# A change to a kernel

A Trainium2 kernel in raw Bass. Each change is traced through the code before it is run; then its result is given, and at the end why.

## The inputs

From the reference program:

~~~python
kernel_name = 'mk_seq_postln_d1_jaxref_r8_c134c4'
~~~

The reference program's inputs, by name, type and shape:

~~~text
L0_attn_x: float32 [4, 512, 256]
L0_attn_w_q: float32 [256, 2048]
L0_attn_b_q: float32 [2048]
L0_attn_w_down: float32 [256, 64]
L0_attn_b_down: float32 [64]
L0_attn_w_up: float32 [64, 1024]
L0_attn_b_up: float32 [1024]
L0_attn_w_o: float32 [2048, 256]
L0_attn_b_o: float32 [256]
L0_attn_qn_w: float32 [128]
L0_attn_kn_w: float32 [128]
L0_attn_gate_w: float32 [16, 128, 128]
L0_attn_gate_b: float32 [16, 128]
L0_ffn_w1: float32 [1024, 256]
L0_ffn_b1: float32 [1024]
L0_ffn_w2: float32 [256, 1024]
L0_ffn_b2: float32 [256]
~~~

## The kernel

This version passes the check below. Parts that the changes do not touch are left out, as marked.

~~~python
from contextlib import ExitStack
import numpy as np
import concourse.bass as bass
from concourse import mybir
F32 = mybir.dt.float32
F32R = mybir.dt.float32r
BF16 = mybir.dt.bfloat16
ALU = mybir.AluOpType
ACT = mybir.ActivationFunctionType
AX_X = mybir.AxisListType.X
P = 128
B, T, DIM = 4, 512, 256
HEADS, HD = 16, 128
NKV = 4
GROUP = HEADS // NKV
LATENT = 64
TOPK = 64
SEL_DIM = 64
SOFTCAP = 30.0
# ... lines 20 to 23 left out
NT = T // P
KD = DIM // P
NF = DFF // P
NQ = HEADS * HD
NK = NKV * HD
# ... lines 29 to 33 left out
CW = sum(PIECE)
BIG = 1.0e5
MASKED = -1.0e30
TAKEN = -3.0e38
ROUNDS = TOPK // 8
ORDER = [64 * a + 2 * i + c for a in range(2) for c in range(2) for i in range(32)]
PARTNER = [64 * a + 2 * i + 1 - c for a in range(2) for c in range(2) for i in range(32)]
C_DIST, C_CAUSAL, C_EYE, C_OFFDIAG = 0, CW, CW + P, CW + 2 * P
C_END = CW + 3 * P
# ... lines 43 to 45 left out
def constants():
# ... lines 47 to 55 left out
    trig = np.stack([c, s]).reshape(2, NT, P, HD).transpose(2, 0, 1, 3).astype(np.float32)
    key = np.arange(P)[:, None]
    for kt in range(NT):
# ... lines 59 to 64 left out
def layer_program(nc, x, w_q, w_down, w_up, w_o, gate_w, w1, w2, biases, gate_b, b_down, b1,
# ... lines 66 to 70 left out
    with ExitStack() as ctx:
        def sb(name, shape, dt=F32):
            return ctx.enter_context(nc.sbuf_tensor(name, shape, dt))
        def sem(name):
            return ctx.enter_context(nc.semaphore(name))
        wqh = sb("wq_hi", [P, KD, NQ], F32R)
        wql = sb("wq_lo", [P, KD, NQ], F32R)
# ... lines 78 to 90 stand in the diff
        pr = sb("probs", [P, 2, CW])
        sq = sb("squares", [P, NK + HD])
        t1 = sb("rot_cos", [P, NK + HD])
        t2 = sb("rot_sin", [P, NK + HD])
        qn = sb("rotated", [P, NK + HD])
        yn = sb("y_T", [P, T])
        yq = sb("y_rows", [P, NT, HD])
        gt = sb("gate_tanh", [P, T])
        yg = sb("y_gated", [P, T])
        r1 = sb("residual", [P, B * NT, DIM])
        con = sb("constants", [P, C_END])
        rope = sb("rope_tables", [P, 4, NT, HD])
        brow = sb("bias_rows", [64, NQ + 2 * DIM], F32R)
        onesr = sb("ones_r", [64, P], F32R)
        fw = sb("small_weights_r", [P, 4096], F32R)
        identb = sb("ident_bf16", [P, P], BF16)
        gb = sb("gate_bias_half", [P, HEADS])
        bd = sb("b_down", [P, 1])
        b1s = sb("b1", [P, NF])
        ssq = sb("sum_squares", [P, 8])
# ... lines 111 to 119 left out
        onesq = sb("ones_square", [P, P])
        ident = con[:, C_EYE:C_OFFDIAG]
        stage = r1[:, :, :].rearrange("p a d -> p (a d)")
        prf = pr[:, :, :].rearrange("p a c -> p (a c)")
        up_in = prf[:, 0:2 * NK]
        down_in = prf[:, 2 * NK:2 * NK + KD * P].rearrange("p (k n) -> p k n", k=KD)
        xin = prf[:, CW:CW + NT * DIM].rearrange("p (j d) -> p j d", j=NT)
        braw = wo[0:1, :, :].rearrange("p a d -> p (a d)")
        wA, wB = fw[:, 0:2 * NK], fw[:, 2 * NK:4 * NK]
        latA, latB = fw[:, 4 * NK:4 * NK + T], fw[:, 4 * NK + T:4 * NK + 2 * T]
        wdr = fw[:, 4 * NK + 2 * T:4 * NK + 2 * T + 2 * KD * P].rearrange("p (a k n) -> p a k n", a=2, k=KD)
# ... lines 131 to 136 stand in the diff
        w2q = wql[:, 1, :].rearrange("p (k n) -> p k n", k=NF)
        wscr = nselT[:, :, :].rearrange("p k t -> p (k t)")
        trig_in = qT_flat[:, 0:2 * NT * HD].rearrange("p (c j d) -> p c j d", c=2, j=NT)
        x1 = work[:, :, :].rearrange("p a (c d) -> p (a c) d", d=DIM)
        hr = wqh[:, 0, :].rearrange("p (a c t) -> p a c t", a=2, c=2)
        gw_flat = gw[:, :, :].rearrange("p h e -> p (h e)")
        r2 = gw_flat[:, 0:NT * DIM].rearrange("p (j d) -> p j d", j=NT)
        ffn_y = gw_flat[:, NT * DIM:].rearrange("p (j d) -> p j d", j=NT)
        ps = ctx.enter_context(nc.psum_tensor("psum", [P, 8, 512], F32))
        sc_ps = ps[:, 0:3, :].rearrange("p a b -> p (a b)")
        z_ps, x_ps = ps[:, 3, :], ps[:, 4, :]
        y_ps = ps[:, 5, 0:(NT - 1) * (HD + 1)].rearrange("p (j d) -> p j d", j=NT - 1)
        y3_ps = ps[:, 2, PIECE[2]:PIECE[2] + HD + 1]
# ... lines 150 to 155 stand in the diff
        gw_in = sem("gw_in")
        r1_in = sem("r1_in")
        x_in = sem("x_in")
        wq_split = sem("wq_split")
        setup_act = sem("setup_act")
# ... lines 161 to 167 stand in the diff
        lat_mm = sem("lat_mm")
        latf_done = sem("latf_done")
        latB_done = sem("latB_done")
        latA_link = sem("latA_link")
        latA_done = sem("latA_done")
        k_mm = sem("k_mm")
        v_mm = sem("v_mm")
        q0_mm = sem("q0_mm")
        ksq_done = sem("ksq_done")
        kss_done = sem("kss_done")
        kt1_done = sem("kt1_done")
        kt2_done = sem("kt2_done")
        v_ev = sem("v_ev")
        krope_link = sem("krope_link")
        kn_done = sem("kn_done")
        ktr_done = sem("ktr_done")
        ktr_ev = sem("ktr_ev")
        s_mm = sem("s_mm")
        s_ev = sem("s_ev")
        xs_out = sem("xs_out")
        small_split = sem("small_split")
# ... lines 189 to 209 left out
        gt_done = sem("gt_done")
# ... lines 211 to 213 left out
        topk_link = sem("topk_link")
        ns_done = sem("ns_done")
        mt_done = sem("mt_done")
        mc_done = sem("mc_done")
# ... lines 218 to 251 left out
        s_out = [sem(f"s_out{i}") for i in range(2)]
        block = ctx.enter_context(nc.Block())
        def batches(eng, body, split_last):
            n = B - 1 if split_last else B
            body(0, False)
            with eng.Fori(1, n) as b:
                body(b, False)
            if split_last:
                body(B - 1, True)
        def heads_view(ap, h):
            return ap.rearrange("p (h d) -> p h d", h=h)
        def blocks_view(ap, h, c):
            return ap.rearrange("p (h a c i) -> p h a c i", h=h, a=2, c=2)[:, :, :, c, :]
        def table_blocks(which, j, c, h):
            v = rope[:, which, j, :].rearrange("p (a c i) -> p a c i", a=2, c=2)[:, :, c, :]
# ... lines 267 to 309 stand in the diff
                sp.wait_ge(ktr_ev, b * NT + NT)
                sp.dma_start(ks[bass.ds(b, 1)].rearrange("a p g t -> p (a g) t"), kT[:]).then_inc(ks_out, 16)
            def load_s(b, qt):
                w = P * (qt + 1)
                sp.dma_start(work[:, qt % 2, 0:w],
                             ss[bass.ds(b, 1), qt, :, 0:w].rearrange("a p t -> (a p) t")).then_inc(s_in[qt % 2], 16)
            batches(sp, keys, True)
            def load_x(b, j):
                sp.dma_start(xh[:, :, P * j:P * (j + 1)].bitcast(F32),
                             xs[bass.ds(b, 1), :, 0, :, P * j:P * (j + 1)].rearrange("a p k t -> p (a k) t")).then_inc(xT_in[j], 16)
                sp.dma_start(xl[:, :, P * j:P * (j + 1)].bitcast(F32),
                             xs[bass.ds(b, 1), :, 1, :, P * j:P * (j + 1)].rearrange("a p k t -> p (a k) t")).then_inc(xT_in[j], 16)
            def load_k(b, g):
                sp.dma_start(kT[:, g, :], ks[bass.ds(b, 1), :, g].rearrange("a p t -> (a p) t")).then_inc(kT_in[g], 16)
# ... lines 324 to 329 stand in the diff
            sp.wait_ge(vs_out, 16 * B)
            sp.wait_ge(ks_out, 16 * B)
            for j in range(NT):
                load_x(0, j)
            load_k(0, 0)
            load_v(0, 0)
# ... lines 336 to 349 stand in the diff
                n = b * STEPS
                sp.wait_ge(ns_done, b * NT + 3)
                load_s(b + 1, 0)
                sp.wait_ge(ns_done, b * NT + 4)
                load_s(b + 1, 1)
                sp.wait_ge(sc_done, n + 4)
                load_k(b + 1, 0)
                sp.wait_ge(ns_done, b * NT + NT + 1)
# ... lines 358 to 360 left out
                sp.wait_ge(ns_done, b * NT + NT + 2)
# ... lines 362 to 389 left out
        def _(pe):
            def mm(o, lhsT, rhs, start, stop):
                return pe.matmul(o, lhsT, rhs, start=start, stop=stop, skip_group_check=True)
            def project(o, cols, j, bias_cols):
                tok = slice(P * j, P * (j + 1))
                for k in range(KD):
                    mm(o, xh[:, k, tok], wqh[:, k, cols], k == 0, False)
# ... lines 397 to 450 stand in the diff
                pe.wait_ge(qT_done, b * STEPS + GROUP * (g + 1))
                pe.wait_ge(kT_in[g], b * 16 + 16)
                pe.wait_ge(th_done, n)
                if not (isinstance(n, int) and n < 2):
                    pe.wait_ge(yq_done, n - 1)
                for kt in range(NT):
# ... lines 457 to 472 left out
            def query(b, s, m_):
# ... lines 474 to 478 left out
                cols = slice(GROUP * HD * u, GROUP * HD * (u + 1))
# ... lines 480 to 508 left out
            def gate(b, s, last):
# ... lines 510 to 512 left out
                mm(z_ps, gw[:, s, :], yn[:], True, True).then_inc(gate_done, 1)
            def turn_mask(tile, qt, evacs):
                pe.wait_ge(ns_done, tile + 1)
# ... lines 516 to 533 stand in the diff
                    if s + 1 < STEPS:
                        scores(b, s + 1)
                    elif not last:
                        scores(b + 1, 0)
                    if s in TURN_AT and not last:
                        turn_mask(b * NT + NT + TURN_AT[s], TURN_AT[s], n + LEAD - 1)
# ... lines 540 to 570 left out
            def ffn(b, last):
                pe.wait_ge(fxlo_done, b * KD + KD)
                for f in range(NF + 1):
# ... lines 574 to 587 left out
                    if f:
                        pe.wait_ge(hlo_done, i)
                        for j in range(NT):
                            for part in range(2):
                                m = mm(ps[:, 4 + j // 2, DIM * (j % 2):DIM * (j % 2 + 1)],
                                       hr[:, (f - 1) % 2, part, P * j:P * (j + 1)], w2q[:, f - 1, :], False, f == NF)
                        m.then_inc(f2_mm, 1)
# ... lines 595 to 649 stand in the diff
                act.wait_ge(sc_done, n + 1)
                act.wait_ge(p_done, n)
                nc.scalar.activation(th[:], sc_ps[:, 0:CW], ACT.Tanh,
                                     scale=1.0 / (SOFTCAP * HD ** 0.5)).then_inc(th_done, 1)
            def exps(b, s):
# ... lines 655 to 658 left out
                nc.scalar.activation(pr[:, s % 2, :], th[:], ACT.Exp, scale=SOFTCAP).then_inc(p_done, 1)
            def squares(m_):
                act.wait_ge(qp_done, m_ + 1)
                act.wait_ge(ss_done, m_)
                nc.scalar.activation(sq[:, 0:NK], z_ps, ACT.Square).then_inc(sq_done, 1)
            def store_y(b, s):
# ... lines 665 to 668 left out
                nc.scalar.activation(yn[:], x_ps, ACT.Copy).then_inc(yn_done, 1)
            def store_queries(m_, u, j, scores_before):
                act.wait_ge(tr_done, m_ + 1)
                act.wait_ge(sc_done, scores_before)
                nc.scalar.activation(qT[:, u % 2, :, P * j:P * (j + 1)], heads_view(x_ps, GROUP),
                                     ACT.Copy).then_inc(qT_done, 1)
            def gate_tanh(b, s):
# ... lines 676 to 683 stand in the diff
                    store_queries(m_ - 1, (m_ - 1) // NT, (m_ - 1) % NT, 0)
            softcap(0, 0)
# ... lines 686 to 709 left out
            def split_x1(b):
                for k in range(KD):
                    act.wait_ge(fxt_done, b * KD + k + 1)
                    act.wait_ge(h_mm, b * NF)
                    nc.scalar.activation(xh[:, k, :], ps[:, k, :], ACT.Copy).then_inc(fxhi_done, 1)
            split_x1(0)
            def ffn(b, last):
                for f in range(NF):
# ... lines 718 to 720 left out
                    nc.scalar.activation(pr[:, f % 2, 0:T], ps[:, 2 + f % 2, :], ACT.Gelu, bias=b1s[:, f:f + 1]).then_inc(h_done, 1)
                    act.wait_ge(f2_mm, i - 1 if f else i)
                    nc.scalar.activation(hr[:, f % 2, 0, :], ps[:, 2 + f % 2, :], ACT.Gelu, bias=b1s[:, f:f + 1]).then_inc(h2_done, 1)
                if not last:
                    split_x1(b + 1)
# ... lines 726 to 763 stand in the diff
                                            rope[:, which, j, :].unsqueeze(1).broadcast_to([P, h, HD]), ALU.mult)
                if first_sem:
                    m.then_inc(first_sem, 1)
            def partners(dst0, src, h, which, j, last_sem):
                w = h * HD
                for c in range(2):
                    m = nc.vector.tensor_tensor(blocks_view(t2[:, dst0:dst0 + w], h, c), blocks_view(src, h, 1 - c),
# ... lines 771 to 809 stand in the diff
                if first == 0:
                    dve.wait_ge(s_in[qt % 2], tb * 32 + 16 * (qt // 2) + 16)
                for r in range(first, end):
                    dve.wait_ge(topk_link, base + 2 * r)
                    dve.sem_inc(passed_dve, 1)
                    nc.vector.max(top8[:], work[:, qt % 2, 0:w]).then_inc(topk_link, 1)
                    dve.wait_ge(topk_link, base + 2 * r + 1)
                    dve.sem_inc(passed_dve, 1)
# ... lines 818 to 828 stand in the diff
                                      x_ps.bitcast(BF16)[:, 0:P * (qt + 1)].rearrange("p (k q) -> p k q", q=P)).then_inc(mc_done, 1)
            def distances(tb, u_before):
                dve.wait_ge(mc_done, tb * NT + NT)
                dve.wait_ge(u_done, u_before)
                for kt in range(NT):
                    o = slice(OFF[kt], OFF[kt] + PIECE[kt])
# ... lines 835 to 837 left out
                dve.wait_ge(D_done, tb + 1)
# ... lines 839 to 850 left out
            def normalise(b, s):
# ... lines 852 to 858 left out
                nc.vector.tensor_tensor(yq[:, 0:NT - 1, :], y_ps[:, :, 0:HD],
                                        den4[:, 0:NT - 1].unsqueeze(2).broadcast_to([P, NT - 1, HD]), ALU.mult)
                nc.vector.tensor_scalar(yq[:, NT - 1, :], y3_ps[:, 0:HD], den4[:, NT - 1:NT], None, ALU.mult).then_inc(yq_done, 1)
            def gated(b, s):
                n = b * STEPS + s
                dve.wait_ge(gt_done, n + 1)
                dve.wait_ge(yn_done, n + 1)
# ... lines 866 to 877 stand in the diff
                half, minus_half = wscale[:, i:i + 1], wscale[:, 2 + i:3 + i]
                dve.wait_ge(fsum_mm, i + 1)
                nc.vector.tensor_scalar(half, x_ps[:, 0:1], 1.0 / (DFF * DIM), QUANT_EPS, ALU.mult, ALU.max).then_inc(fscale_link, 1)
                dve.wait_ge(fscale_link, 2 * i + 1)
                nc.vector.tensor_scalar(minus_half, half, -0.5, None, ALU.mult)
                nc.vector.tensor_scalar(half, half, 0.5, None, ALU.mult).then_inc(fscale_link, 1)
# ... lines 884 to 886 left out
                nc.vector.scalar_tensor_tensor(wql[:, i, :], wraw, half, wscr,
                                               ALU.is_gt, ALU.subtract).then_inc(ffnw_done, 1)
# ... lines 889 to 967 left out
            def ffn(b, last):
# ... lines 969 to 986 left out
                for a in range(2):
                    nc.vector.tensor_tensor(r2[:, 2 * a:2 * a + 2, :], ps[:, 4 + a, :].rearrange("p (c d) -> p c d", c=2),
                                            r1[:, bass.ds(b * NT + 2 * a, 2), :], ALU.add).then_inc(r2_done, 1)
                ln2_statistics(b)
            batches(dve, ffn, True)
            ln2(B - 1)
        @block.gpsimd
        def _(pool):
            nc.gpsimd.memset(mhalf[:], -0.5).then_inc(setup_pool, 1)
            pool.wait_ge(setup_pool, 1)
            def keys(b, last):
                for j in range(NT):
                    i = b * NT + j
                    r = rstd[:, 8 * (j % 2):8 * (j % 2) + NKV + 1]
                    pool.wait_ge(kss_done, i + 1)
                    pool.wait_ge(krope_link, 3 * i)
                    pool.sem_inc(passed_pool, 1)
                    nc.gpsimd.tensor_scalar(msq[:, 0:NKV + 1], ssq[:, 0:NKV + 1], 1.0 / HD, RMS_EPS, ALU.mult,
                                            ALU.add).then_inc(krope_link, 1)
                    pool.wait_ge(krope_link, 3 * i + 1)
# ... lines 1007 to 1014 stand in the diff
                pool.wait_ge(qn_done, m_)
                pool.sem_inc(passed_pool, 1)
                nc.gpsimd.tensor_scalar(msq[:, 0:GROUP], ssq[:, 0:GROUP], 1.0 / HD, RMS_EPS, ALU.mult,
                                        ALU.add).then_inc(rope_link, 1)
# ... lines 1019 to 1022 left out
                nc.gpsimd.tensor_tensor(qn[:, 0:NK], t1[:, 0:NK], t2[:, 0:NK], ALU.add).then_inc(rope_link, 1)
                pool.wait_ge(rope_link, 3 * m_ + 3)
                nc.gpsimd.tensor_tensor(heads_view(qn[:, 0:NK], GROUP), heads_view(qn[:, 0:NK], GROUP),
                                        rstd[:, 0:GROUP].unsqueeze(2).broadcast_to([P, GROUP, HD]), ALU.mult).then_inc(qn_done, 1)
# ... lines 1027 to 1034 stand in the diff
                        query_tile(b * STEPS + s + LEAD - 1)
            batches(pool, heads, True)
            def rstd1(b):
                pool.wait_ge(st1_done, b + 1)
                pool.sem_inc(passed_pool, 1)
                nc.gpsimd.tensor_scalar(msq[:, 0:NT], mv[:, 0, :, 1], LN_EPS, None, ALU.add).then_inc(fpool1_link, 1)
                pool.wait_ge(fpool1_link, b + 1)
                nc.gpsimd.tensor_tensor(rstd[:, 0:NT], msq[:, 0:NT], mhalf[:, 0:NT], ALU.pow).then_inc(frstd1_done, 1)
            def rstd2(b):
                pool.wait_ge(st2_done, b + 1)
                pool.sem_inc(passed_pool, 1)
                nc.gpsimd.tensor_scalar(msq[:, 4:4 + NT], mv[:, 1, :, 1], LN_EPS, None, ALU.add).then_inc(fpool2_link, 1)
# ... lines 1047 to 1054 left out
def kernel(**inputs):
# ... lines 1056 to 1062 left out
    qn, kn = a["attn_qn_w"], a["attn_kn_w"]
# ... lines 1064 to 1088 left out
~~~

## The check

Each version is built for the chip and then run in the instruction-level simulator with its race detector on. The run must end, and the outputs must be finite and agree with the reference within bounds. A version can fail by a data race, a semaphore race, a deadlock, NaN or inf, wrong values, a read of memory that it has not written, or a refusal by the build. The simulator fills memory that was never written with NaN and refuses most reads of bytes that still belong to an earlier tile. The race detector takes semaphore waits and drains, with what follows from them, as order. Queue order serves between TensorE's matmuls and transposes, except in the row-tile case below; on another engine it does not order a compute instruction's write after an earlier compute instruction's read, whatever the distance. It also counts as data races, when nothing orders them, two engines on one PSUM bank and 32-partition quadrant, reads included; two matmuls from different row tiles of one tiling mode into one bank and quadrant; and two Pool instructions in which different Q7 cores both read or both write the same 16 partitions, the cores being counted from each operand's start partition. A wait on an engine's compute instruction covers its earlier compute instructions. Most reads of SBUF or PSUM bytes last written under another tensor's name are refused, padding included.

## Change 1, to the kernel above

~~~diff
--- before.py
+++ after.py
@@ -78,13 +78,13 @@
         xh = sb("xT_hi", [P, KD, T], F32R)
         xl = sb("xT_lo", [P, KD, T], F32R)
         kT = sb("kT", [P, NKV, T])
-        V = sb("V_and_ones", [P, NT, NKV, HD + 1])
+        V = sb("V_and_twos", [P, NT, NKV, HD + 1])
         gw = sb("gate_w", [P, HEADS, HD])
-        wo = sb("w_o_half", [P, HEADS, DIM])
+        wo = sb("w_o", [P, HEADS, DIM])
         qT = sb("qT", [P, 2, GROUP, T])
         D = sb("distance", [P, CW])
         nselT = sb("not_selected_T", [P, NT, T], BF16)
-        nsel = sb("not_selected", [P, T], BF16)
+        nsel = sb("not_selected", [P, 2, T], BF16)
         work = sb("sel_work", [P, 2, T])
         s_out_sb = sb("sel_scores", [P, 2, T])
         th = sb("softcapped", [P, CW])
@@ -131,6 +131,9 @@
         latf = yn[:, :]
         nw = gt[:, :].rearrange("p (w d) -> p w d", w=4)
         q0T = yg[:, :]
+        LAG = 2
+        QN = (qn[:, :], th[:, 0:NK + HD])
+        K_BANKS = ((3, 5), (0, 1))
         qT_flat = qT[:, :, :, :].rearrange("p a g t -> p (a g t)")
         wraw = rope[:, :, :, :].rearrange("p w j d -> p (w j d)")
         w1q = wql[:, 0, :].rearrange("p (k f) -> p k f", k=KD)
@@ -150,6 +153,8 @@
         o_ps = ps[:, 6:8, :]
         w_in = sem("w_in")
         con_in = sem("con_in")
+        trig_loaded = sem("trig_loaded")
+        misc_in = sem("misc_in")
         small_in = sem("small_in")
         braw_in = sem("braw_in")
         wo_in = sem("wo_in")
@@ -161,7 +166,9 @@
         setup_dve = sem("setup_dve")
         setup_pool = sem("setup_pool")
         tables_done = sem("tables_done")
+        rows_zeroed = sem("rows_zeroed")
         brow_done = sem("brow_done")
+        brow_link = sem("brow_link")
         xtr_done = sem("xtr_done")
         xhi_done = sem("xhi_done")
         xlo_done = sem("xlo_done")
@@ -267,43 +274,49 @@
             return v.unsqueeze(1).broadcast_to([P, h, 2, 32])
         TOPK_AT = {0: (0, 0, 4), 1: (0, 4, 8), 2: (1, 0, 3), 3: (1, 3, 6), 4: (1, 6, 8), 5: (2, 0, 3),
                    6: (2, 3, 6), 7: (2, 6, 8), 8: (3, 0, 2), 9: (3, 2, 4), 10: (3, 4, 6), 11: (3, 6, 8)}
+        FIRST_TOPK_KEYS = {0: (0, 0, 4), 1: (0, 4, 8), 2: (1, 0, 3), 3: (1, 3, 6), 4: (1, 6, 8)}
+        FIRST_TOPK = {0: (2, 0, 7), 1: (2, 7, 8), 2: (3, 0, 3), 3: (3, 3, 6), 4: (3, 6, 8)}
+        MASK_AFTER = {1: 0, 2: 1, 3: 2, 5: 3}
         TURN_AT = {2: 0, 5: 1, 8: 2, 12: 3}
         TOPK_LINKS = 2 * ROUNDS + 1
         SCALE_AT = (11, 13)
         @block.sync
         def _(sp):
-            sp.dma_start(stage.rearrange("p (k n) -> p k n", k=KD),
-                         w_q.rearrange("(k p) n -> p k n", p=P)).then_inc(w_in, 16)
-            sp.dma_start(con[:], table).then_inc(con_in, 16)
-            sp.dma_start(trig_in, trig).then_inc(con_in, 16)
-            sp.dma_start(braw[:, 0:biases.shape[1]], biases).then_inc(braw_in, 16)
-            sp.dma_start(up_in[0:LATENT, :], w_up).then_inc(small_in, 16)
-            sp.dma_start(up_in[LATENT:P, :], w_up).then_inc(small_in, 16)
-            sp.dma_start(down_in[:, :, 0:LATENT], w_down.rearrange("(k p) n -> p k n", p=P)).then_inc(small_in, 16)
-            sp.dma_start(down_in[:, :, LATENT:P], w_down.rearrange("(k p) n -> p k n", p=P)).then_inc(small_in, 16)
-            sp.dma_start(nw, norm_w.partition_broadcast(P)).then_inc(small_in, 16)
-            sp.dma_start(gb[:], gate_b).then_inc(small_in, 16)
-            sp.dma_start(bd[:], b_down).then_inc(small_in, 16)
-            sp.dma_start(b1s[:], b1).then_inc(small_in, 16)
-            sp.dma_start(gw[:], gate_w.rearrange("h d e -> d h e")).then_inc(gw_in, 16)
             def load_batch(b):
                 sp.dma_start(xin, x[bass.ds(b, 1)].rearrange("a (j p) d -> p (a j) d", p=P)).then_inc(x_in, 16)
             load_batch(0)
+            sp.dma_start(con[:], table).then_inc(con_in, 16)
+            sp.dma_start(down_in[:, :, 0:LATENT], w_down.rearrange("(k p) n -> p k n", p=P)).then_inc(small_in, 16)
+            sp.dma_start(down_in[:, :, LATENT:P], w_down.rearrange("(k p) n -> p k n", p=P)).then_inc(small_in, 16)
+            sp.dma_start(up_in[0:LATENT, :], w_up).then_inc(small_in, 16)
+            sp.dma_start(up_in[LATENT:P, :], w_up).then_inc(small_in, 16)
+            sp.dma_start(bd[:], b_down).then_inc(small_in, 16)
+            sp.dma_start(braw[:, 0:biases.shape[1]], biases).then_inc(braw_in, 16)
+            sp.dma_start(trig_in, trig).then_inc(trig_loaded, 16)
+            sp.dma_start(nw, norm_w.partition_broadcast(P)).then_inc(trig_loaded, 16)
+            sp.dma_start(stage.rearrange("p (k n) -> p k n", k=KD),
+                         w_q.rearrange("(k p) n -> p k n", p=P)).then_inc(w_in, 16)
+            sp.dma_start(gb[:], gate_b).then_inc(misc_in, 16)
+            sp.dma_start(b1s[:], b1).then_inc(misc_in, 16)
+            sp.dma_start(gw[:], gate_w.rearrange("h d e -> d h e")).then_inc(gw_in, 16)
             def keys(b, last):
+                if last:
+                    for i in range(2):
+                        sp.wait_ge(s_out[i], 16 * (NT // 2))
+                    load_s(0, 0)
+                    load_s(0, 1)
                 sp.wait_ge(xlo_done, b * KD + KD)
                 sp.dma_start(xs[bass.ds(b, 1), :, 0].rearrange("a p k t -> p (a k) t"), xh[:].bitcast(F32)).then_inc(xs_out, 16)
                 sp.dma_start(xs[bass.ds(b, 1), :, 1].rearrange("a p k t -> p (a k) t"), xl[:].bitcast(F32)).then_inc(xs_out, 16)
                 if not last:
                     load_batch(b + 1)
-                else:
-                    for i in range(2):
-                        sp.wait_ge(s_out[i], 16 * (NT // 2))
-                    load_s(0, 0)
-                    load_s(0, 1)
                 for j in range(NT):
                     sp.wait_ge(s_ev, b * NT + j + 1)
                     sp.dma_start(ss[bass.ds(b, 1), j, :, 0:P * (j + 1)].rearrange("a p t -> (a p) t"),
                                  s_out_sb[:, j % 2, 0:P * (j + 1)]).then_inc(s_out[j % 2], 16)
+                    if last and j == 1:
+                        sp.wait_ge(ns_done, 1)
+                        load_s(0, 2)
                 sp.wait_ge(v_ev, b * NT + NT)
                 sp.dma_start(vs[bass.ds(b, 1)].rearrange("a p k (g d) -> p (a k) g d", g=NKV),
                              V[:, :, :, 0:HD]).then_inc(vs_out, 16)
@@ -324,6 +337,8 @@
             def load_v(b, g):
                 sp.dma_start(V[:, :, g, 0:HD],
                              vs[bass.ds(b, 1), :, :, HD * g:HD * (g + 1)].rearrange("a p k n -> p (a k) n")).then_inc(v_in[g], 16)
+            sp.wait_ge(ns_done, 2)
+            load_s(0, 3)
             sp.wait_ge(xs_out, 32 * B)
             for i in range(2):
                 sp.wait_ge(s_out[i], 16 * (NT // 2) * B)
@@ -336,14 +351,10 @@
             for g in range(1, NKV):
                 load_k(0, g)
                 load_v(0, g)
-            sp.wait_ge(brow_done, 3)
+            sp.wait_ge(brow_done, 4)
             sp.dma_start(wo[:], w_o.rearrange("(h d) n -> d h n", d=HD)).then_inc(wo_in, 16)
-            sp.wait_ge(wq_split, 1)
+            sp.wait_ge(wq_split, KD + 1)
             sp.dma_start(r1[:], x.rearrange("b (j p) d -> p (b j) d", p=P)).then_inc(r1_in, 16)
-            sp.wait_ge(ns_done, 1)
-            load_s(0, 2)
-            sp.wait_ge(ns_done, 2)
-            load_s(0, 3)
             def heads(b, last):
                 if last:
                     return
@@ -397,54 +408,60 @@
                     mm(o, xl[:, k, tok], wqh[:, k, cols], False, False)
                     mm(o, xh[:, k, tok], wql[:, k, cols], False, False)
                 return mm(o, onesr[:], brow[:, bias_cols], False, True)
-            pe.wait_ge(con_in, 32)
-            pe.wait_ge(setup_dve, 1)
-            pe.wait_ge(brow_done, 3)
-            pe.wait_ge(setup_act, 5)
-            pe.wait_ge(wq_split, 1)
-            pe.wait_ge(small_split, 1)
+            pe.wait_ge(con_in, 16)
             def turn_x(b):
                 pe.wait_ge(x_in, b * 16 + 16)
                 pe.wait_ge(xlo_done, b * KD)
+                pe.wait_ge(kt2_done, b * NT)
                 for k in range(KD):
                     for j in range(NT):
                         m = pe.transpose(ps[:, k, P * j:P * (j + 1)], xin[:, j, P * k:P * (k + 1)], ident)
                     m.then_inc(xtr_done, 1)
+            def latent(b):
+                pe.wait_ge(xlo_done, b * KD + KD)
+                for k in range(KD):
+                    mm(ps[:, 5, :], wdr[:, 0, k, :], xh[:, k, :], k == 0, False)
+                    mm(ps[:, 5, :], wdr[:, 1, k, :], xh[:, k, :], False, False)
+                    m = mm(ps[:, 5, :], wdr[:, 0, k, :], xl[:, k, :], False, k == KD - 1)
+                m.then_inc(lat_mm, 1)
             turn_x(0)
+            pe.wait_ge(small_split, 1)
+            latent(0)
+            pe.wait_ge(setup_act, 3)
+            pe.wait_ge(wq_split, 1)
+            pe.wait_ge(brow_done, 3)
             def keys(b, last):
-                pe.wait_ge(xlo_done, b * KD + KD)
-                pe.wait_ge(s_ev, b * NT)
-                for k in range(KD):
-                    mm(ps[:, 2, :], wdr[:, 0, k, :], xh[:, k, :], k == 0, False)
-                    mm(ps[:, 2, :], wdr[:, 1, k, :], xh[:, k, :], False, False)
-                    m = mm(ps[:, 2, :], wdr[:, 0, k, :], xl[:, k, :], False, k == KD - 1)
-                m.then_inc(lat_mm, 1)
                 pe.wait_ge(latA_done, b + 1)
                 pe.wait_ge(latB_done, b + 1)
-                for j in range(NT + 1):
+                for j in range(NT + LAG):
                     i = b * NT + j
                     tok = slice(P * j, P * (j + 1))
                     if j < NT:
-                        pe.wait_ge(kt2_done, i)
-                        mm(ps[:, 3, :], latA[:, tok], wA[:, 0:NK], True, False)
-                        mm(ps[:, 3, :], latB[:, tok], wB[:, 0:NK], False, True).then_inc(k_mm, 1)
-                        project(ps[:, 5, 0:HD], slice(0, HD), j, slice(0, HD)).then_inc(q0_mm, 1)
+                        k_bank, q_bank = K_BANKS[j % 2]
+                        if not (isinstance(i, int) and i < 2):
+                            pe.wait_ge(kt2_done, i - 1)
+                        mm(ps[:, k_bank, :], latA[:, tok], wA[:, 0:NK], True, False)
+                        mm(ps[:, k_bank, :], latB[:, tok], wB[:, 0:NK], False, True).then_inc(k_mm, 1)
+                        project(ps[:, q_bank, 0:HD], slice(0, HD), j, slice(0, HD)).then_inc(q0_mm, 1)
                         pe.wait_ge(v_ev, i)
                         mm(ps[:, 4, :], latA[:, tok], wA[:, NK:2 * NK], True, False)
                         mm(ps[:, 4, :], latB[:, tok], wB[:, NK:2 * NK], False, True).then_inc(v_mm, 1)
+                    elif j == NT and not last:
+                        turn_x(b + 1)
                     elif not last:
-                        turn_x(b + 1)
-                    if j >= 1:
-                        p = slice(P * (j - 1), P * j)
-                        pe.wait_ge(kn_done, i)
-                        pe.wait_ge(ktr_ev, i - 1)
+                        latent(b + 1)
+                    if j >= LAG:
+                        t = i - LAG
+                        p = slice(P * (j - LAG), P * (j - LAG + 1))
+                        pe.wait_ge(kn_done, t + 1)
+                        pe.wait_ge(ktr_ev, t)
+                        rotated = QN[j % 2]
                         for g in range(NKV):
-                            pe.transpose(ps[:, 6, P * g:P * (g + 1)], qn[:, HD * g:HD * (g + 1)], ident)
-                        pe.transpose(ps[:, 7, 0:P], qn[:, NK:NK + HD], ident).then_inc(ktr_done, 1)
-                        pe.wait_ge(ktr_ev, i)
-                        pe.wait_ge(s_ev, i - 1)
-                        pe.wait_ge(latf_done, b + 1)
-                        mm(ps[:, 2, 0:P * j], q0T[0:SEL_DIM, p], kT[0:SEL_DIM, 0, 0:P * j], True, True).then_inc(s_mm, 1)
+                            pe.transpose(ps[:, 6, P * g:P * (g + 1)], rotated[:, HD * g:HD * (g + 1)], ident)
+                        pe.transpose(ps[:, 7, 0:P], rotated[:, NK:NK + HD], ident).then_inc(ktr_done, 1)
+                        pe.wait_ge(ktr_ev, t + 1)
+                        pe.wait_ge(s_ev, t)
+                        mm(ps[:, 2, 0:p.stop], q0T[0:SEL_DIM, p], kT[0:SEL_DIM, 0, 0:p.stop], True, True).then_inc(s_mm, 1)
             batches(pe, keys, True)
             def scores(b, s):
                 g, n = s // GROUP, b * STEPS + s
@@ -516,18 +533,20 @@
                 pe.wait_ge(qT_done, evacs)
                 xb = x_ps.bitcast(BF16)
                 for kt in range(qt + 1):
-                    m = pe.transpose(xb[:, P * kt:P * (kt + 1)], nsel[:, P * kt:P * (kt + 1)], identb[:])
+                    m = pe.transpose(xb[:, P * kt:P * (kt + 1)], nsel[:, qt % 2, P * kt:P * (kt + 1)], identb[:])
                 m.then_inc(mt_done, 1)
             for m_ in range(LEAD):
                 query(0, m_, m_)
                 if m_ >= 1:
-                    pe.wait_ge(mc_done, min(m_ - 1, NT))
+                    pe.wait_ge(mc_done, sum(k < m_ for k in MASK_AFTER))
                     turn_queries(m_ - 1, 0)
-                    if m_ - 1 < NT:
-                        turn_mask(m_ - 1, m_ - 1, m_)
+                    if m_ in MASK_AFTER:
+                        if m_ == 1:
+                            pe.wait_ge(setup_dve, 1)
+                        turn_mask(MASK_AFTER[m_], MASK_AFTER[m_], m_)
             scores(0, 0)
             pe.wait_ge(gw_in, 16)
-            pe.wait_ge(setup_pool, 2)
+            pe.wait_ge(wo_in, 16)
             def heads(b, last):
                 for s in range(STEPS):
                     n = b * STEPS + s
@@ -595,55 +614,65 @@
             batches(pe, ffn, True)
         @block.scalar
         def _(act):
-            act.wait_ge(w_in, 16)
-            for k in range(KD):
-                nc.scalar.activation(wqh[:, k, :], stage[:, NQ * k:NQ * (k + 1)], ACT.Copy).then_inc(setup_act, 1)
-            act.wait_ge(small_in, 16 * 8)
-            nc.scalar.activation(wA, up_in, ACT.Copy).then_inc(setup_act, 1)
-            nc.scalar.activation(wdr[:, 0], down_in, ACT.Copy).then_inc(setup_act, 1)
-            nc.scalar.mul(gb[:], gb[:], 0.5).then_inc(setup_act, 1)
+            def split_wq(k, cols):
+                nc.scalar.activation(wqh[:, k, cols], stage[:, NQ * k + cols.start:NQ * k + cols.stop], ACT.Copy).then_inc(setup_act, 1)
             def split_x(b):
                 act.wait_ge(xs_out, b * 32)
                 act.wait_ge(q0_mm, b * NT)
                 for k in range(KD):
                     act.wait_ge(xtr_done, b * KD + k + 1)
                     nc.scalar.activation(xh[:, k, :], ps[:, k, :], ACT.Copy).then_inc(xhi_done, 1)
+            act.wait_ge(small_in, 16 * 5)
+            nc.scalar.activation(wdr[:, 0], down_in, ACT.Copy).then_inc(setup_act, 1)
             split_x(0)
-            def keys(b, last):
+            nc.scalar.activation(wA, up_in, ACT.Copy).then_inc(setup_act, 1)
+            def latent(b):
                 act.wait_ge(lat_mm, b + 1)
                 act.wait_ge(latA_done, b)
                 act.wait_ge(latB_done, b)
-                nc.scalar.activation(latf, ps[:, 2, :], ACT.Identity, bias=bd[:]).then_inc(latf_done, 1)
+                nc.scalar.activation(latf, ps[:, 5, :], ACT.Identity, bias=bd[:]).then_inc(latf_done, 1)
                 act.wait_ge(latf_done, b + 1)
                 act.wait_ge(v_mm, b * NT)
                 nc.scalar.activation(latB[0:LATENT, :], latf[0:LATENT, :], ACT.Copy).then_inc(latB_done, 1)
-                for j in range(NT + 1):
+            latent(0)
+            act.wait_ge(w_in, 16)
+            nc.scalar.activation(wqh[:, :, 0:HD], stage.rearrange("p (k n) -> p k n", k=KD)[:, :, 0:HD],
+                                 ACT.Copy).then_inc(setup_act, 1)
+            def keys(b, last):
+                for j in range(NT + LAG):
                     i = b * NT + j
                     if j < NT:
+                        k_bank, q_bank = K_BANKS[j % 2]
                         act.wait_ge(k_mm, i + 1)
                         act.wait_ge(kss_done, i)
-                        nc.scalar.activation(sq[:, 0:NK], ps[:, 3, :], ACT.Square)
+                        nc.scalar.activation(sq[:, 0:NK], ps[:, k_bank, :], ACT.Square)
                         act.wait_ge(q0_mm, i + 1)
-                        nc.scalar.activation(sq[:, NK:], ps[:, 5, 0:HD], ACT.Square).then_inc(ksq_done, 1)
-                    if j >= 1:
+                        nc.scalar.activation(sq[:, NK:], ps[:, q_bank, 0:HD], ACT.Square).then_inc(ksq_done, 1)
+                    if 1 <= j <= NT:
                         act.wait_ge(krope_link, 3 * i)
+                        rotated = QN[(j - 1) % 2]
                         for h in range(NKV + 1):
-                            m = nc.scalar.mul(qn[:, HD * h:HD * (h + 1)], qn[:, HD * h:HD * (h + 1)],
+                            m = nc.scalar.mul(rotated[:, HD * h:HD * (h + 1)], rotated[:, HD * h:HD * (h + 1)],
                                               rstd[:, 8 * ((j - 1) % 2) + h:8 * ((j - 1) % 2) + h + 1])
                         m.then_inc(kn_done, 1)
                     if j < NT:
                         act.wait_ge(v_mm, i + 1)
                         act.wait_ge(vs_out, b * 16)
                         nc.scalar.activation(V[:, j, :, 0:HD], heads_view(ps[:, 4, :], NKV), ACT.Copy).then_inc(v_ev, 1)
+                    elif j == NT and not last:
+                        split_x(b + 1)
                     elif not last:
-                        split_x(b + 1)
-                    if j >= 1:
-                        act.wait_ge(ktr_done, i)
+                        latent(b + 1)
+                    if j >= LAG:
+                        t = i - LAG
+                        act.wait_ge(ktr_done, t + 1)
                         act.wait_ge(ks_out, b * 16)
-                        act.wait_ge(s_mm, i - 1)
-                        tok = slice(P * (j - 1), P * j)
+                        act.wait_ge(s_mm, t)
+                        tok = slice(P * (j - LAG), P * (j - LAG + 1))
                         nc.scalar.activation(kT[:, :, tok], heads_view(ps[:, 6, :], NKV), ACT.Copy)
                         nc.scalar.activation(q0T[:, tok], ps[:, 7, 0:P], ACT.Copy).then_inc(ktr_ev, 1)
+                    if isinstance(b, int) and b == 0 and 1 <= j <= KD:
+                        split_wq(j - 1, slice(HD, NQ))
             batches(act, keys, True)
             def softcap(b, s):
                 n = b * STEPS + s
@@ -676,8 +705,10 @@
                 n = b * STEPS + s
                 act.wait_ge(gate_done, n + 1)
                 act.wait_ge(yg_done, n)
-                nc.scalar.activation(gt[:], z_ps, ACT.Tanh, scale=0.5, bias=gb[:, s:s + 1]).then_inc(gt_done, 1)
-            act.wait_ge(setup_act, 5)
+                nc.scalar.activation(gt[:], z_ps, ACT.Tanh, bias=gb[:, s:s + 1]).then_inc(gt_done, 1)
+            act.wait_ge(misc_in, 32)
+            nc.scalar.mul(gb[:], gb[:], 0.5).then_inc(setup_act, 1)
+            act.wait_ge(setup_act, 3 + KD + 1)
             for m_ in range(LEAD):
                 squares(m_)
                 if m_ >= 1:
@@ -726,38 +757,62 @@
             batches(act, ffn, True)
         @block.vector
         def _(dve):
-            nc.vector.memset(brow[:].bitcast(F32), 0.0).then_inc(brow_done, 1)
+            nc.vector.memset(V[:, :, :, HD:HD + 1], 2.0)
+            nc.vector.memset(wB[LATENT:P, :].bitcast(F32), 0.0)
+            nc.vector.memset(latB[LATENT:P, :].bitcast(F32), 1.0)
             nc.vector.memset(onesr[:].bitcast(F32), 1.0)
-            nc.vector.memset(V[:, :, :, HD:HD + 1], 1.0)
             nc.vector.memset(onesq[:], 1.0)
-            nc.vector.memset(latB[LATENT:P, :].bitcast(F32), 1.0)
-            nc.vector.memset(wB[LATENT:P, :].bitcast(F32), 0.0)
-            dve.wait_ge(con_in, 32)
+            nc.vector.memset(brow[:].bitcast(F32), 0.0).then_inc(rows_zeroed, 1)
+            dve.wait_ge(con_in, 16)
             nc.vector.tensor_copy(identb[:], ident).then_inc(setup_dve, 1)
+            dve.wait_ge(setup_act, 1)
+            nc.vector.tensor_tensor(wdr[:, 1], down_in, wdr[:, 0].bitcast(F32), ALU.subtract).then_inc(small_split, 1)
+            def split_x(b):
+                for k in range(KD):
+                    dve.wait_ge(xhi_done, b * KD + k + 1)
+                    nc.vector.tensor_tensor(xl[:, k, :], ps[:, k, :], xh[:, k, :].bitcast(F32), ALU.subtract).then_inc(xlo_done, 1)
+            split_x(0)
             NB = NQ + 2 * DIM
+            b_up = braw[:, NB:NB + 2 * NK]
+            b_up_hi = work[0:1, :, :].rearrange("p a t -> p (a t)")
             dve.wait_ge(braw_in, 16)
+            dve.wait_ge(rows_zeroed, 1)
+            nc.vector.tensor_copy(wB[64:65, :], b_up)
+            nc.vector.tensor_copy(brow[0:1, 0:HD], braw[:, 0:HD]).then_inc(brow_done, 1)
             dve.wait_ge(brow_done, 1)
-            dve.wait_ge(setup_dve, 1)
-            nc.vector.tensor_copy(brow[0:1, :], braw[:, 0:NB])
-            nc.vector.tensor_copy(wB[64:65, :], braw[:, NB:NB + 2 * NK]).then_inc(brow_done, 1)
+            nc.vector.tensor_tensor(brow[32:33, 0:HD], braw[:, 0:HD], brow[0:1, 0:HD].bitcast(F32), ALU.subtract)
+            nc.vector.tensor_copy(b_up_hi, wB[64:65, :].bitcast(F32)).then_inc(brow_done, 1)
+            dve.wait_ge(setup_act, 2)
+            nc.vector.tensor_tensor(wB[0:LATENT, :], up_in[0:LATENT, :], wA[0:LATENT, :].bitcast(F32), ALU.subtract)
             dve.wait_ge(brow_done, 2)
-            nc.vector.tensor_tensor(brow[32:33, :], braw[:, 0:NB], brow[0:1, :].bitcast(F32), ALU.subtract)
-            nc.vector.tensor_copy(th[0:1, 0:2 * NK], wB[64:65, :].bitcast(F32)).then_inc(setup_dve, 1)
-            dve.wait_ge(setup_dve, 2)
-            nc.vector.tensor_tensor(wB[96:97, :], braw[:, NB:NB + 2 * NK], th[0:1, 0:2 * NK],
-                                    ALU.subtract).then_inc(brow_done, 1)
-            dve.wait_ge(setup_act, KD)
-            nc.vector.tensor_tensor(wql[:, :, :].rearrange("p k n -> p (k n)"), stage,
-                                    wqh[:, :, :].rearrange("p k n -> p (k n)").bitcast(F32), ALU.subtract).then_inc(wq_split, 1)
-            dve.wait_ge(setup_act, KD + 2)
-            nc.vector.tensor_tensor(wB[0:LATENT, :], up_in[0:LATENT, :], wA[0:LATENT, :].bitcast(F32), ALU.subtract)
-            nc.vector.tensor_tensor(wdr[:, 1], down_in, wdr[:, 0].bitcast(F32), ALU.subtract).then_inc(small_split, 1)
-            dve.wait_ge(small_in, 16 * 8)
-            for w in range(4):
+            nc.vector.tensor_tensor(wB[96:97, :], b_up, b_up_hi, ALU.subtract).then_inc(brow_done, 1)
+            def latent(b):
+                dve.wait_ge(latf_done, b + 1)
+                dve.wait_ge(v_mm, b * NT)
+                nc.vector.tensor_copy(latA, latf).then_inc(latA_link, 1)
+                dve.wait_ge(latA_link, b + 1)
+                nc.vector.tensor_tensor(latA[LATENT:P, :], latf[LATENT:P, :], latA[LATENT:P, :].bitcast(F32),
+                                        ALU.subtract).then_inc(latA_done, 1)
+            latent(0)
+            stage_k = stage.rearrange("p (k n) -> p k n", k=KD)
+            dve.wait_ge(setup_act, 3)
+            nc.vector.tensor_tensor(wql[:, :, 0:HD], stage_k[:, :, 0:HD], wqh[:, :, 0:HD].bitcast(F32),
+                                    ALU.subtract).then_inc(wq_split, 1)
+            dve.wait_ge(trig_loaded, 32)
+            for w in (2, 3, 0, 1):
                 m = nc.vector.tensor_tensor(rope[:, w], trig_in[:, w % 2],
                                             nw[:, w, :].unsqueeze(1).broadcast_to([P, NT, HD]), ALU.mult)
             m.then_inc(tables_done, 1)
             dve.wait_ge(tables_done, 1)
+            def rest_of_biases():
+                nc.vector.tensor_copy(brow[0:1, HD:NB], braw[:, HD:NB]).then_inc(brow_link, 1)
+                dve.wait_ge(brow_link, 1)
+                nc.vector.tensor_tensor(brow[32:33, HD:NB], braw[:, HD:NB], brow[0:1, HD:NB].bitcast(F32),
+                                        ALU.subtract).then_inc(brow_done, 1)
+            def rest_of_wq(k):
+                dve.wait_ge(setup_act, 3 + k + 1)
+                nc.vector.tensor_tensor(wql[:, k, HD:NQ], stage_k[:, k, HD:NQ], wqh[:, k, HD:NQ].bitcast(F32),
+                                        ALU.subtract).then_inc(wq_split, 1)
             def rotate(dst0, src, h, which, j, first_sem=None):
                 w = h * HD
                 m = nc.vector.tensor_tensor(heads_view(t1[:, dst0:dst0 + w], h), heads_view(src, h),
@@ -771,39 +826,6 @@
                                                 table_blocks(which + 1, j, c, h), ALU.mult)
                 if last_sem:
                     m.then_inc(last_sem, 1)
-            def split_x(b):
-                for k in range(KD):
-                    dve.wait_ge(xhi_done, b * KD + k + 1)
-                    nc.vector.tensor_tensor(xl[:, k, :], ps[:, k, :], xh[:, k, :].bitcast(F32), ALU.subtract).then_inc(xlo_done, 1)
-            split_x(0)
-            def keys(b, last):
-                dve.wait_ge(latf_done, b + 1)
-                dve.wait_ge(v_mm, b * NT)
-                nc.vector.tensor_copy(latA, latf).then_inc(latA_link, 1)
-                dve.wait_ge(latA_link, b + 1)
-                nc.vector.tensor_tensor(latA[LATENT:P, :], latf[LATENT:P, :], latA[LATENT:P, :].bitcast(F32),
-                                        ALU.subtract).then_inc(latA_done, 1)
-                for j in range(NT + 1):
-                    i = b * NT + j
-                    if j < NT:
-                        dve.wait_ge(ksq_done, i + 1)
-                        dve.wait_ge(krope_link, 3 * i)
-                        nc.vector.tensor_reduce(ssq[:, 0:NKV + 1], heads_view(sq[:], NKV + 1), AX_X, ALU.add).then_inc(kss_done, 1)
-                        rotate(0, ps[:, 3, :], NKV, 2, j)
-                        rotate(NK, ps[:, 5, 0:HD], 1, 0, j)
-                        partners(0, ps[:, 3, :], NKV, 2, j, None)
-                        partners(NK, ps[:, 5, 0:HD], 1, 0, j, kt2_done)
-                    elif not last:
-                        split_x(b + 1)
-                    if j >= 1:
-                        dve.wait_ge(s_mm, i)
-                        dve.wait_ge(s_out[(j - 1) % 2], b * 32 + 16 * ((j - 1) // 2))
-                        w = P * (j - 1)
-                        if w:
-                            nc.vector.tensor_copy(s_out_sb[:, (j - 1) % 2, 0:w], ps[:, 2, 0:w])
-                        nc.vector.tensor_tensor(s_out_sb[:, (j - 1) % 2, w:w + P], ps[:, 2, w:w + P],
-                                                con[:, C_CAUSAL:C_EYE], ALU.add).then_inc(s_ev, 1)
-            batches(dve, keys, True)
             def topk(tb, qt, first, end):
                 w = P * (qt + 1)
                 base = (tb * NT + qt) * TOPK_LINKS
@@ -818,11 +840,47 @@
                     nc.vector.match_replace(work[:, qt % 2, 0:w], top8[:], work[:, qt % 2, 0:w], TAKEN).then_inc(topk_link, 1)
                 if end == ROUNDS:
                     dve.wait_ge(topk_link, base + 2 * ROUNDS)
-                    dve.wait_ge(mt_done, tb * NT + qt)
-                    nc.vector.tensor_scalar(nsel[:, 0:w], work[:, qt % 2, 0:w], 0.5 * TAKEN, None, ALU.is_gt).then_inc(topk_link, 1)
+                    if not (isinstance(tb, int) and tb * NT + qt < 2):
+                        dve.wait_ge(mt_done, tb * NT + qt - 1)
+                    nc.vector.tensor_scalar(nsel[:, qt % 2, 0:w], work[:, qt % 2, 0:w], 0.5 * TAKEN, None, ALU.is_gt).then_inc(topk_link, 1)
                     dve.wait_ge(topk_link, base + TOPK_LINKS)
-                    nc.vector.tensor_tensor(nsel[:, w - P:w], nsel[:, w - P:w], con[:, C_OFFDIAG:C_END],
+                    nc.vector.tensor_tensor(nsel[:, qt % 2, w - P:w], nsel[:, qt % 2, w - P:w], con[:, C_OFFDIAG:C_END],
                                             ALU.mult).then_inc(ns_done, 1)
+            def keys(b, last):
+                for j in range(NT + LAG):
+                    i = b * NT + j
+                    if j < NT:
+                        k_bank, q_bank = K_BANKS[j % 2]
+                        dve.wait_ge(ksq_done, i + 1)
+                        if not (isinstance(i, int) and i == 0):
+                            dve.wait_ge(krope_link, 3 * i - 2)
+                        nc.vector.tensor_reduce(ssq[:, 0:NKV + 1], heads_view(sq[:], NKV + 1), AX_X, ALU.add).then_inc(kss_done, 1)
+                        dve.wait_ge(krope_link, 3 * i)
+                        rotate(0, ps[:, k_bank, :], NKV, 2, j)
+                        rotate(NK, ps[:, q_bank, 0:HD], 1, 0, j)
+                        partners(0, ps[:, k_bank, :], NKV, 2, j, None)
+                        partners(NK, ps[:, q_bank, 0:HD], 1, 0, j, kt2_done)
+                    elif j == NT and not last:
+                        split_x(b + 1)
+                    elif not last:
+                        latent(b + 1)
+                    if isinstance(b, int) and b == 0:
+                        if j == 0:
+                            rest_of_biases()
+                        if j in (2, 3):
+                            rest_of_wq(j - 2)
+                    if last and j in FIRST_TOPK_KEYS:
+                        topk(0, *FIRST_TOPK_KEYS[j])
+                    if j >= LAG:
+                        t, q = i - LAG, j - LAG
+                        dve.wait_ge(s_mm, t + 1)
+                        dve.wait_ge(s_out[q % 2], b * 32 + 16 * (q // 2))
+                        w = P * q
+                        if w:
+                            nc.vector.tensor_copy(s_out_sb[:, q % 2, 0:w], ps[:, 2, 0:w])
+                        nc.vector.tensor_tensor(s_out_sb[:, q % 2, w:w + P], ps[:, 2, w:w + P],
+                                                con[:, C_CAUSAL:C_EYE], ALU.add).then_inc(s_ev, 1)
+            batches(dve, keys, True)
             def store_mask(tb, qt):
                 dve.wait_ge(mt_done, tb * NT + qt + 1)
                 nc.vector.tensor_copy(nselT[:, 0:qt + 1, P * qt:P * (qt + 1)],
@@ -866,12 +924,12 @@
                 dve.wait_ge(wo_done, n)
                 nc.vector.scalar_tensor_tensor(yg[:], gt[:], 1.0, yn[:], ALU.add, ALU.mult).then_inc(yg_done, 1)
             for m_ in range(LEAD):
+                if m_ in FIRST_TOPK:
+                    topk(0, *FIRST_TOPK[m_])
                 rotate_cos(m_, m_ % NT)
                 rotate_sin(m_, m_ % NT)
-                if 1 <= m_ <= NT:
-                    store_mask(0, m_ - 1)
-                if m_ < NT:
-                    topk(0, m_, 0, ROUNDS)
+                if m_ in MASK_AFTER:
+                    store_mask(0, MASK_AFTER[m_])
             distances(0, 0)
             biased(0, 0)
             def ternary(i):
@@ -1007,8 +1065,9 @@
                     pool.wait_ge(kn_done, i - 1 if j else i)
                     nc.gpsimd.tensor_tensor(r, msq[:, 0:NKV + 1], mhalf[:, 0:NKV + 1], ALU.pow).then_inc(krope_link, 1)
                     pool.wait_ge(kt2_done, i + 1)
-                    pool.wait_ge(ktr_done, i)
-                    nc.gpsimd.tensor_tensor(qn[:], t1[:], t2[:], ALU.add).then_inc(krope_link, 1)
+                    if not (isinstance(i, int) and i < 2):
+                        pool.wait_ge(ktr_done, i - 1)
+                    nc.gpsimd.tensor_tensor(QN[j % 2], t1[:], t2[:], ALU.add).then_inc(krope_link, 1)
             batches(pool, keys, True)
             def query_tile(m_):
                 pool.wait_ge(ss_done, m_ + 1)
@@ -1027,8 +1086,6 @@
             pool.wait_ge(kn_done, B * NT)
             for m_ in range(LEAD - 1):
                 query_tile(m_)
-            pool.wait_ge(wo_in, 16)
-            nc.gpsimd.tensor_scalar(wo[:], wo[:], 0.5, None, ALU.mult).then_inc(setup_pool, 1)
             def heads(b, last):
                 for s in range(STEPS):
                     if s + LEAD - 1 < STEPS or not last:
~~~

### Trace

1. Hunks in order.
 - Buffers: `V` ones become twos, `wo` is whole, `nsel` gets two slots.
 - Aliases: `QN` = `qn` and `th[:, 0:640]`; `K_BANKS` = (3,5) and (0,1); `LAG` = 2.
 - Semaphores: `trig_loaded`, `misc_in`, `rows_zeroed`, `brow_link`.
 - SP: load order, early `load_s`.
 - PE: latent in bank 5, transposes two tiles late, masks by `MASK_AFTER`.
 - ACT: split of `w_q` in pieces, `gate_tanh` without scale.
 - DVE: set-up order, biases in two parts, top-k inside `keys`.
 - Pool: `QN`, no halving of `wo`.

2. Arithmetic. Is the gate still right? The doubled column doubles the denominator, so `yn` holds y/2 and `z_ps` holds z/2. `ACT.Tanh, bias=gb` with gb halved gives tanh((z+b)/2). `(gt+1)*yn` is then sigmoid·y, and `wo` unhalved is what remains. `load_v` writes only `0:HD`, so the twos survive. PE replaces `setup_pool` 2 by `wo_in` 16, the direct producer. Values agree.

3. Space. `nsel` grows by 1024 B. Printed tensors: wq 32768, x 8192, kT 8192, V 8256, gw 8192, wo 16384, qT 16384, D 5120, nselT 4096, nsel 2048, work 4096, s_out 4096, th 5120, pr 10240, sq/t1/t2/qn 10240, yn/yq/gt/yg 8192, r1 16384, con 6656 (CW taken as 1280), rope 8192, brow 10240, onesr 512, fw 16384, identb 256, small 132, onesq 512: 210884. Against about 212,800 B, about 1,900 B remain for lines 111-119, whose named users (rstd, msq, mhalf, top8, den4, mv, wscale) take tens of bytes each. It probably fits; those declarations are left out.

4. Set-up counts. `small_in` gets down, down, up, up, bd = 80, matching `16 * 5`. `trig_loaded` gets trig and nw = 32. `misc_in` gets gb and b1 = 32. `setup_act`: wdr 1, wA 2, wqh head columns 3, `split_wq` 4 and 5, gb 6 = `3 + KD + 1`. `wq_split`: 1 + 2 = KD+1. `brow_done`: hi 1, b_up_hi 2, wB[96] 3, rest 4. SP overwrites `braw` (in `wo`) only after 4, and `stage` (in `r1`) only after `wq_split` 3, which follows ACT's reads through `setup_act` 4 and 5.

5. Bias rows. Does anything read unwritten or unordered bytes? `rows_zeroed` 1 covers all the memsets before it, including wB[64:128]. wB[64] is read for `b_up_hi` after `brow_done` 1, and `b_up_hi` is read after `brow_done` 2. It has 1024 columns in `work`, as `2 * NK` needs. Both inputs of each subtract start at partition 0, so the quadrant warning of the Trainium skill's VectorE page does not apply. PE reads `brow[:, 0:HD]` while DVE later writes `HD:NB`: disjoint columns. Full columns are needed after `keys`, and PE's later `kt2_done` waits cover DVE's `rest_of_biases` and, by the final `s_ev`/query chain, `rest_of_wq`.

6. Start-up order. PE `turn_x(0)` needs x and con; `small_split` needs ACT's wdr; `latent(0)` needs `xlo_done` 2. ACT does wdr, `split_x(0)`, wA, `latent(0)`, wqh head; DVE does split, biases (the last of them after `setup_act` 2), `latent(0)`, then `setup_act` 3. Each engine waits on something earlier on the others; no cycle.

7. PSUM banks in `keys`. The Trainium skill's PSUM page has any two engines colliding within a bank and quadrant. Tile 2 writes bank 3 after `kt2_done` 1, so tile 0's reads are over; DVE's reads follow ACT's by `ksq_done`. Odd tiles use 0 and 1: PE's latent wait on `xlo_done` puts them after both split readers. `turn_x(b+1)` waits `kt2_done` (b+1)*NT = 4, freeing 0, 1, 3 and 5. Latent writes bank 5, ACT reads it, and the next batch's tile 0 waits `latB_done`, which follows `latf_done`. Bank 2: `s_mm` t+1 waits `s_ev` t. Banks 6 and 7: `ktr_ev` t.

8. `QN`. Pool at i writes slot j%2 after `ktr_done` i-1, so tile i-2's transposes are over; NT is even, so slots alternate across batches. ACT at j scales `QN[(j-1)%2]` after `krope_link` 3i. PE uses `QN[j%2]` for tile j-2: same parity. `ssq` is rewritten after `krope_link` 3i-2, which is Pool's read of tile i-1; `t1` after 3i. `rstd` slot reuse waits `kn_done` i-1. All close. `softcap` overwrites `th` only after `sc_done`, which follows all key transposes.

9. Progress, batch 0. ACT j=2: `ksq` 3, `kn_done` 2, V2, then `ktr_done` 1. PE j=2: K2, V2 (v_ev 2 from ACT j=1), transposes of tile 0, `ktr_ev` 1, `s_mm` 1. j=4: PE `turn_x(1)` after `kt2_done` 4; ACT `split_x(1)`; DVE `split_x(1)`; tile 2. j=5: latent(1) after `xlo_done` 4, then ACT's and DVE's `latent(1)`, tile 3. `latA`/`latB` rewriting waits `v_mm` 4. Does `rest_of_wq(0)` at DVE j=2 block? ACT issued `split_wq(0)` at the end of j=1. It moves on.

10. Early top-k. In the last batch SP issues `load_s(0,0)` and `(0,1)` first, after `s_out` 32, at most one store per semaphore being in flight. DVE finishes mask 0 at j=1; SP after storing j=1 waits `ns_done` 1 and reloads slot 0. Mask 1 ends at j=4; SP then loads slot 1. DVE's j=4 store needs `s_out[0]` 112, from SP's j=0 store, before SP's wait. No cycle. `nsel` slot reuse waits `mt_done` m-1, i.e. mask m-2 transposed.

11. Heads prologue. DVE m_=1 runs `topk(2,7,8)`, waiting `mt_done` 1 before rotating tile 1. PE at m_=1 gets mask 0 after `query(0,1)` and `turn_queries(0)`, which need tile 0. ACT's `squares(1)` needs `qp_done` 2 and `ss_done` 1. Fine. m_=2: `mc_done` 1; m_=3: 2; m_=4: 3; m_=5: 3, then mask 3, `ns_done` 4 from m_=4.

12. Is m_=5 reached? LEAD's line is left out. `turn_mask(..., n + LEAD - 1)` places a step's query turn after its scores. `scores(0,4)` in step 3 needs `qT_done` 8, with LEAD-1+3 turns made by then, so LEAD is at least 6. Mask 3 runs. With LEAD exactly 6, the next write of `x_ps` after mask 3 depends on waits in lines left out.

13. Weighing. No printed line yields a certain fault. The riskiest new access is Pool's write of the alternating `QN` slot, closed by `pool.wait_ge(ktr_done, i - 1)`. Residual doubts are the space margin and the wait after mask 3. The forecast is a pass.

Verdict before the run: it passes the check (chance of passing: 80 in 100).

### Result

The version passed the check.

## Why change 1 passed

A near version failed with a data race:

~~~text
RaceCondition: Serialization hazard (Pool instruction with Q7 core 4 writing SBUF partitions 64-79 then Pool instruction with Q7 core 0 writing SBUF partitions 64-79): the earlier instruction is Pool instruction #5 and engine Pool is only synchronized with Pool instructions through #4 when the current instruction issues; two Q7 cores both reading, or both writing, the same 16 SBUF partitions at the same time can corrupt data and hang the Pool engine (seen on trn2 hardware). Make the Pool engine wait for the earlier instruction's completion before it issues the current one.
Earlier instruction:
[cut]
~~~

From that version to this one:

~~~diff
--- before.py
+++ after.py
@@ -167,4 +167,5 @@
         setup_pool = sem("setup_pool")
         tables_done = sem("tables_done")
+        rows_zeroed = sem("rows_zeroed")
         brow_done = sem("brow_done")
         brow_link = sem("brow_link")
@@ -275,5 +276,5 @@
                    6: (2, 3, 6), 7: (2, 6, 8), 8: (3, 0, 2), 9: (3, 2, 4), 10: (3, 4, 6), 11: (3, 6, 8)}
         FIRST_TOPK_KEYS = {0: (0, 0, 4), 1: (0, 4, 8), 2: (1, 0, 3), 3: (1, 3, 6), 4: (1, 6, 8)}
-        FIRST_TOPK = {0: (2, 0, 8), 1: (3, 0, 2), 2: (3, 2, 4), 3: (3, 4, 6), 4: (3, 6, 8)}
+        FIRST_TOPK = {0: (2, 0, 7), 1: (2, 7, 8), 2: (3, 0, 3), 3: (3, 3, 6), 4: (3, 6, 8)}
         MASK_AFTER = {1: 0, 2: 1, 3: 2, 5: 3}
         TURN_AT = {2: 0, 5: 1, 8: 2, 12: 3}
@@ -758,4 +759,9 @@
         def _(dve):
             nc.vector.memset(V[:, :, :, HD:HD + 1], 2.0)
+            nc.vector.memset(wB[LATENT:P, :].bitcast(F32), 0.0)
+            nc.vector.memset(latB[LATENT:P, :].bitcast(F32), 1.0)
+            nc.vector.memset(onesr[:].bitcast(F32), 1.0)
+            nc.vector.memset(onesq[:], 1.0)
+            nc.vector.memset(brow[:].bitcast(F32), 0.0).then_inc(rows_zeroed, 1)
             dve.wait_ge(con_in, 16)
             nc.vector.tensor_copy(identb[:], ident).then_inc(setup_dve, 1)
@@ -769,15 +775,16 @@
             NB = NQ + 2 * DIM
             b_up = braw[:, NB:NB + 2 * NK]
+            b_up_hi = work[0:1, :, :].rearrange("p a t -> p (a t)")
             dve.wait_ge(braw_in, 16)
-            dve.wait_ge(setup_pool, 2)
+            dve.wait_ge(rows_zeroed, 1)
             nc.vector.tensor_copy(wB[64:65, :], b_up)
             nc.vector.tensor_copy(brow[0:1, 0:HD], braw[:, 0:HD]).then_inc(brow_done, 1)
             dve.wait_ge(brow_done, 1)
             nc.vector.tensor_tensor(brow[32:33, 0:HD], braw[:, 0:HD], brow[0:1, 0:HD].bitcast(F32), ALU.subtract)
-            nc.vector.tensor_copy(pr[0:1, 1, 0:2 * NK], wB[64:65, :].bitcast(F32)).then_inc(brow_done, 1)
+            nc.vector.tensor_copy(b_up_hi, wB[64:65, :].bitcast(F32)).then_inc(brow_done, 1)
             dve.wait_ge(setup_act, 2)
             nc.vector.tensor_tensor(wB[0:LATENT, :], up_in[0:LATENT, :], wA[0:LATENT, :].bitcast(F32), ALU.subtract)
             dve.wait_ge(brow_done, 2)
-            nc.vector.tensor_tensor(wB[96:97, :], b_up, pr[0:1, 1, 0:2 * NK], ALU.subtract).then_inc(brow_done, 1)
+            nc.vector.tensor_tensor(wB[96:97, :], b_up, b_up_hi, ALU.subtract).then_inc(brow_done, 1)
             def latent(b):
                 dve.wait_ge(latf_done, b + 1)
@@ -1045,10 +1052,5 @@
         def _(pool):
             nc.gpsimd.memset(mhalf[:], -0.5).then_inc(setup_pool, 1)
-            nc.gpsimd.memset(wB[LATENT:P, :].bitcast(F32), 0.0)
-            nc.gpsimd.memset(brow[:].bitcast(F32), 0.0)
-            nc.gpsimd.memset(latB[LATENT:P, :].bitcast(F32), 1.0)
-            nc.gpsimd.memset(onesr[:].bitcast(F32), 1.0)
-            nc.gpsimd.memset(onesq[:], 1.0).then_inc(setup_pool, 1)
-            pool.wait_ge(setup_pool, 2)
+            pool.wait_ge(setup_pool, 1)
             def keys(b, last):
                 for j in range(NT):
~~~

The place that breaks most easily is the zeroing and ones-filling of half-height operands. This version keeps those fills on the Vector engine: `nc.vector.memset(wB[LATENT:P, :].bitcast(F32), 0.0)` through `brow`, closed by `rows_zeroed`. Pool keeps only the `mhalf` fill, followed by `pool.wait_ge(setup_pool, 1)`.

The near version issued the same fills on Pool with no wait between them. Cores are counted from the operand's start partition. A fill starting at partition 0 and reaching 64-79 uses core 4 there; one starting at `LATENT` (64) uses core 0. The message reports that pair, with Pool instruction #5 first. The likely pair is `mhalf`, then `wB[LATENT:P]`; `mhalf`'s shape is left out. The rule comes from the check and the message.

The differing lines suggest two further faults, not run. `(2, 0, 8)` at the first prologue step would wait for `mt_done` 1 before rotating tile 0, while PE reaches that mask only after turning tile 0's queries: a cycle, which `(2, 0, 7)` avoids. The scratch `pr[0:1, 1, 0:2 * NK]` overlaps `xin`, which SP may reload once `xlo_done` is 2; `b_up_hi` in `work` avoids that.

On a chip. No chip run of this version is shown, and a pass in the simulator leaves that open.

The trace in hindsight. The forecast was right. None of the steps fails. Its reasons are incomplete: no step tests Pool's core mapping, the fault of the near version; step 13 names the `QN` write as the riskiest access instead. Step 5 does establish that `rows_zeroed` covers the Vector fills and that `b_up_hi` has its 1024 columns. Step 11 places `topk(2,7,8)`, "waiting `mt_done` 1 before rotating tile 1", which keeps the prologue free of that cycle.

Recounted, the sum in step 3 is 210884 B, leaving about 1,900 B of about 212,800. Steps 3 and 12 rested on left-out declarations and on an inferred LEAD. The pass settles both doubts for this check: the tensors fit, and the wait after mask 3 suffices.

To carry over. When set-up fills are placed on Pool, compare the start partitions of the operands: fills starting at 0 and at 64 that share partitions use different Q7 cores and need a completion wait or an explicit drain between them, or another engine.
